# A change to a kernel

A Trainium2 kernel in raw Bass. Each change is traced through the code before it is run; then its result is given, and at the end why.

## The inputs

From the reference program:

~~~python
kernel_name = 'mk_perceiver_d2_seqx_r2_6d8007'
~~~

The reference program's inputs, by name, type and shape:

~~~text
x: float32 [32, 32, 512]
ctx_1024: float32 [32, 257, 512]
L0_xattn_Wq: float32 [512, 512]
L0_xattn_bq: float32 [512]
L0_xattn_Wk: float32 [512, 512]
L0_xattn_bk: float32 [512]
L0_xattn_Wv: float32 [512, 512]
L0_xattn_bv: float32 [512]
L0_attn_ln_gamma: float32 [512]
L0_attn_ln_beta: float32 [512]
L0_attn_w_qkv: float32 [3072, 512]
L0_attn_w_out: float32 [512, 1024]
L0_attn_b_out: float32 [512]
L0_ffn_gate_w: float32 [16, 512]
L0_ffn_gate_bias: float32 [16]
L0_ffn_w1: float32 [16, 256, 512]
L0_ffn_w2: float32 [16, 512, 256]
L0_ffn_w3: float32 [16, 256, 512]
L0_ffn_ws1: float32 [256, 512]
L0_ffn_ws2: float32 [512, 256]
L0_ffn_ws3: float32 [256, 512]
L1_xattn_W_Q: float32 [512, 512]
L1_xattn_b_Q: float32 [512]
L1_xattn_W_K: float32 [512, 512]
L1_xattn_b_K: float32 [512]
L1_xattn_W_V: float32 [512, 512]
L1_xattn_b_V: float32 [512]
L1_xattn_W_O: float32 [512, 512]
L1_xattn_b_O: float32 [512]
L1_attn_wq: float32 [512, 64]
L1_attn_wk: float32 [512, 64]
L1_attn_wv: float32 [512, 64]
L1_attn_fcq_w: float32 [64, 1024]
L1_attn_fcq_b: float32 [1024]
L1_attn_fck_w: float32 [64, 1024]
L1_attn_fck_b: float32 [1024]
L1_attn_fcv_w: float32 [64, 1024]
L1_attn_fcv_b: float32 [1024]
L1_attn_fco_w: float32 [1024, 512]
L1_attn_fco_b: float32 [512]
L1_ffn_w12: float32 [8, 2048, 512]
L1_ffn_w3: float32 [8, 512, 1024]
L1_ffn_gate_w: float32 [8, 512]
~~~

## The kernel

This version passes the check below. Parts that the changes do not touch are left out, as marked.

~~~python
from contextlib import ExitStack
import numpy as np
import concourse.bass as bass
from concourse import mybir
F32 = mybir.dt.float32
F32R = mybir.dt.float32r
U32 = mybir.dt.uint32
ALU = mybir.AluOpType
ACT = mybir.ActivationFunctionType
AX_X = mybir.AxisListType.X
P = 128
B, NQ, D = 32, 32, 512
S = 257
SE = 258
T = B * NQ
NT = T // P
SEQ = P // NQ
DC = D // P
# ... lines 19 to 21 left out
HH = 8
# ... lines 23 to 28 left out
LEAD = 2
# ... lines 30 to 32 left out
F_SIZE, R_SIZE = 74 * 256, 69 * 256
# ... lines 34 to 37 left out
        self.engine, self.sem, self.done, self.turn, self.k, self.per = engine, sem, 0, 0, 0, 0
# ... lines 39 to 61 left out
def build(nc, d, out):
    with ExitStack() as ctx:
        def sb(name, shape, dt=F32):
            return ctx.enter_context(nc.sbuf_tensor(name, shape, dt))
        layer_sems = []
        def sem(name):
            layer_sems.append(nc.alloc_semaphore(name=name))
            return layer_sems[-1]
# ... lines 70 to 82 left out
        ident = sb("ident", [P, P])
# ... lines 84 to 87 left out
        banks = ctx.enter_context(nc.psum_tensor("banks", [P, 8, 512], F32))
        ones, earlier = sb("ones", [P, P], F32R), sb("earlier", [P, P], F32R)
        def mm3(psum, lh, ll, rh, rl, first=True, last=True):
            pe.matmul(psum, lh, rh, start=first, stop=False)
            pe.matmul(psum, lh, rl, start=False, stop=False)
            return pe.matmul(psum, ll, rh, start=False, stop=last)
# ... lines 94 to 100 left out
        def layer_norm(tag, affine=None, ahead=None, keep=None):
# ... lines 102 to 122 left out
            with nc.Block() as block:
# ... lines 124 to 134 left out
                def _(eng):
# ... lines 136 to 144 left out
                    if affine:
                        links.link(dve.tensor_tensor(var2, moments[:, :, 1], rstd[:], ALU.mult))
                        dve.tensor_tensor(var2, var2, rstd[:], ALU.mult).then_inc(s_mom, 1)
                        eng.wait_ge(s_root, 2)
                        links.link(dve.reciprocal(rstd2, root))
                        links.link(dve.tensor_tensor(rstd[:], rstd[:], rstd2, ALU.mult))
                        eng.wait_ge(affine[2], 32)
                    else:
                        dve.scalar_tensor_tensor(offset, moments[:, :, 0], -1.0, rstd[:], ALU.mult, ALU.mult).then_inc(s_off, 1)
                    def normalise(n):
                        wait_free(eng, n)
                        mean, r = moments[:, n, 0:1], rstd[:, n:n + 1]
                        if affine:
                            links.link(dve.scalar_tensor_tensor(xn[n % LX], x[:, n, :], mean, gain, ALU.subtract, ALU.mult))
                            ins = dve.scalar_tensor_tensor(xn[n % LX], xn[n % LX], r, shift, ALU.mult, ALU.add)
                        else:
                            ins = dve.tensor_scalar(xn[n % LX], x[:, n, :], mean, r, ALU.subtract, ALU.mult)
# ... lines 162 to 173 left out
                def _(eng):
# ... lines 175 to 189 left out
                    for n in range(NT):
                        eng.wait_ge(s_turned, n + 1)
                        act.activation(xh[:, :, n * P:(n + 1) * P], chunks(banks[:, n % L, :]), ACT.Copy).then_inc(s_hi, 1)
# ... lines 193 to 200 left out
                def _(eng):
                    for n in range(NT):
# ... lines 203 to 205 left out
                        for c in range(DC):
                            ins = pe.transpose(banks[:, n % L, c * P:(c + 1) * P], xn[n % LX][:, c * P:(c + 1) * P], ident[:])
                        ins.then_inc(s_turned, 1)
        def split_programs(tag, weights, staging):
# ... lines 210 to 213 left out
            def load(eng, which=range(len(weights))):
                for k in which:
# ... lines 216 to 218 left out
            def high(eng, which=range(len(weights))):
                for k in which:
                    eng.wait_ge(s_ld[k], 16)
                    act.activation(weights[k][0], staging[k % slots], ACT.Copy).then_inc(s_hi[k], 1)
            def low(eng, which=range(len(weights))):
                for k in which:
# ... lines 225 to 231 left out
        def gain_loads(eng=None):
            if eng is None:
# ... lines 234 to 238 left out
        def cross_one_head():
# ... lines 240 to 245 left out
            ct = [[f.take(DC, S) for _ in range(SEQ)], None]
            cl = [f.take(D) for _ in range(2)]
            f3 = f.at
            cn = [[Area(fa, F_SIZE, f2 + 2 * D * j).take(2, D) for j in range(SEQ)], None]
            u_row, away = f.take(D), f.take(D)
            n_area = Area(na, N_SIZE)
# ... lines 252 to 258 stand in the diff
                sem(f"xa_{n}") for n in ("x_loaded", "ident_made", "biases", "wq_loaded", "wk_loaded", "wv_loaded"))
            s_qh, s_kh, s_vh, s_ql, s_kl, s_vl = (
                sem(f"xa_{n}") for n in ("wq_high", "wk_high", "wv_high", "wq_low", "wk_low", "wv_low"))
            s_parts, s_bb, s_ur, s_urk, s_bbm, s_tk = (
                sem(f"xa_{n}") for n in ("bias_parts", "bias_product", "u_row", "u_row_kept", "bias_sum", "through_k"))
            s_fold, s_mh, s_ml, s_links0, s_links1 = (
                sem(f"xa_{n}") for n in ("folded", "m_high", "m_low", "links0", "links1"))
            s_mom, s_root, s_xn, s_turned, s_hi, s_lo, s_mm, s_out = (
                sem(f"xa_{n}") for n in ("moments", "root", "normed", "turned", "high", "low", "product", "taken"))
# ... lines 268 to 278 stand in the diff
            wv, r_values = (r.take(DC, D), r.take(DC, D)), r.at
            m = r.take(DC, D), r.take(DC, D)
            with nc.sbuf_tensor("ra_fold", [P, R_FOLD], F32R) as ra2:
                r = Area(ra2, R_FOLD)
                wq, wk = (r.take(DC, D), r.take(DC, D)), (r.take(DC, D), r.take(DC, D))
                bq_parts, bk_wide = r.take(DC, 2), (r.take(DC, P), r.take(DC, P))
                with nc.Block() as block:
                    @block.sync
                    def _(eng):
                        eng.dma_start(staging[0], columns(d["L0_xattn_WqT"])).then_inc(s_wq, 16)
                        eng.dma_start(staging[1], columns(d["L0_xattn_WkT"])).then_inc(s_wk, 16)
# ... lines 290 to 298 stand in the diff
                    def _(eng):
                        pool.memset(ident[:], 0.0).then_inc(s_id, 1)
                        pool.memset(epst[:], LN_EPS)
                        pool.memset(plain, 1.0).then_inc(s_id, 1)
                        eng.wait_ge(s_id, 2)
                        pool.affine_select(out=ident[:], in_=ident[:], compare_op=ALU.not_equal, fill=1.0,
# ... lines 305 to 311 left out
                    def _(eng):
# ... lines 313 to 316 left out
                        act.activation(wq[0], staging[0], ACT.Copy).then_inc(s_qh, 1)
                        eng.wait_ge(s_wk, 16)
                        act.activation(wk[0], staging[1], ACT.Copy).then_inc(s_kh, 1)
                        eng.wait_ge(s_ur, 1)
                        act.activation(u_row, banks[:, 0, :], ACT.Copy).then_inc(s_urk, 1)
                        for c in range(DC):
# ... lines 323 to 326 left out
                            act.activation(m[0][:, c, :], banks[:, MB + c, :], ACT.Copy).then_inc(s_mh, 1)
                        for n in range(NT):
                            eng.wait_ge(s_turned, n + 1)
                            act.activation(xh[:, :, n * P:(n + 1) * P], chunks(banks[:, n % L, :]), ACT.Copy).then_inc(s_hi, 1)
                        eng.wait_ge(s_wv, 16)
                        act.activation(wv[0], staging[2], ACT.Copy).then_inc(s_vh, 1)
                    @block.vector
                    def _(eng):
# ... lines 335 to 345 left out
                        dve.tensor_tensor(product, bq, bk, ALU.mult).then_inc(s_parts, 1)
                        eng.wait_ge(s_qh, 1)
                        dve.tensor_tensor(wq[1], staging[0], wq[0].bitcast(F32), ALU.subtract).then_inc(s_ql, 1)
                        eng.wait_ge(s_kh, 1)
                        dve.tensor_tensor(wk[1], staging[1], wk[0].bitcast(F32), ALU.subtract).then_inc(s_kl, 1)
# ... lines 351 to 358 left out
                        def normalise(n):
                            if n >= L:
                                eng.wait_ge(s_turned, n - L + 1)
                            dve.tensor_scalar(xn[n % L], x[:, n, :], moments[:, n, 0:1], rstd[:, n:n + 1], ALU.subtract,
                                              ALU.mult).then_inc(s_xn, 1)
# ... lines 364 to 379 left out
                    def _(eng):
                        eng.wait_ge(s_ql, 1)
# ... lines 382 to 388 left out
                        eng.wait_ge(s_kl, 1)
# ... lines 390 to 395 left out
                        def turn(n):
# ... lines 397 to 399 left out
                            for c in range(DC):
                                ins = pe.transpose(banks[:, n % L, c * P:(c + 1) * P], xn[n % L][:, c * P:(c + 1) * P], ident[:])
# ... lines 402 to 417 left out
            with nc.sbuf_tensor("fa_cross", [P, F_CROSS], F32) as fa2:
                f = Area(fa2, F_CROSS)
                ct[1] = [f.take(DC, S) for _ in range(SEQ)]
                cn[1] = [f.take(2, D) for _ in range(SEQ)]
                with nc.Block() as block:
# ... lines 423 to 429 stand in the diff
                        eng.wait_ge(s_tk, 1)
                        links.link(dve.reduce_sum(through_k, banks[:, MB + 3, 0:2 * DC].rearrange("p (c k) -> p c k", k=2), AX_X))
                        for j, (h, c) in enumerate(jobs):
                            eng.wait_ge(s_mm, j + 1)
# ... lines 434 to 437 left out
                            links.link(dve.scalar_tensor_tensor(away, x[:, j, :], moments[:, j, 0:1], u_row, ALU.subtract,
                                                                ALU.mult))
                            links.link(dve.reduce_sum(shift[:, j:j + 1], away, AX_X))
                        links.link(dve.tensor_tensor(shift, shift, rstd[:], ALU.mult))
# ... lines 442 to 459 left out
                pr = [f.take(S) for _ in range(2)]
                pt = [f.take(3, P) for _ in range(2)]
                own, last = f.take(SEQ), [f.take(SEQ) for _ in range(2)]
# ... lines 463 to 468 stand in the diff
                with nc.Block() as block:
                    @block.sync
                    def _(eng):
                        gain_loads(eng)
                        with eng.Fori(0, NT // 2 - 1) as i:
# ... lines 474 to 482 stand in the diff
                        eng.wait_ge(s_own, 1)
                        pool.affine_select(out=own, in_=own, compare_op=ALU.is_ge, fill=0.0, base=0,
                                           pattern=[[-NQ, SEQ]], channel_multiplier=1).then_inc(s_own, 1)
                        eng.wait_ge(s_own, 2)
                        pool.affine_select(out=own, in_=own, compare_op=ALU.is_gt, fill=0.0, base=NQ,
                                           pattern=[[NQ, SEQ]], channel_multiplier=-1).then_inc(s_own, 1)
                    @block.scalar
                    def _(eng):
                        def q_tile(n, u):
                            eng.wait_ge(s_sc, SEQ * n + SEQ)
                            act.activation(qg[u], qp[:, :, bass.ts(n, P)], ACT.Copy).then_inc(s_qg, 1)
                        def exps(n, u):
                            eng.wait_ge(s_bias, n + 1)
                            act.activation(pr[u], banks[:, u, 0:S], ACT.Exp, bias=bias[:, u:u + 1], scale=scale,
                                           accum_out=rs[:, u:u + 1]).then_inc(s_exp, 1)
# ... lines 498 to 513 stand in the diff
                    def _(eng):
                        links = Links(eng, s_links)
                        eng.sem_inc(s_pt, LEAD)
                        eng.sem_inc(s_a, LEAD)
                        eng.sem_inc(s_al, 1)
                        eng.sem_inc(s_xa, 1)
                        def softmax_top(n, u):
# ... lines 521 to 524 left out
                            dve.tensor_scalar(bias[:, u:u + 1], top[:, u:u + 1], sh, -scale, ALU.subtract,
                                              ALU.mult).then_inc(s_bias, 1)
                        def last_p(n, u):
                            eng.wait_ge(s_exp, n + 1 + LEAD)
                            dve.tensor_scalar(last[u], own, pr[u][:, S - 1:S], None, ALU.mult).then_inc(s_last, 1)
# ... lines 530 to 544 stand in the diff
                            dve.tensor_tensor(x[:, n, :], x[:, n, :], a[u], ALU.add).then_inc(s_xa, 1)
                            row_statistics(eng, s_xa, n + 2, s_passed, n)
                        links.enter(0, 4)
                        softmax_top(0, 0)
# ... lines 549 to 573 left out
                    def _(eng):
                        eng.sem_inc(s_sc, 2 * SEQ)
                        eng.sem_inc(s_pv, SEQ)
                        def scores(n, u, k):
                            eng.wait_ge(s_qg, n + 1)
                            eng.wait_ge(s_exp, n + 1)
                            for j in range(SEQ):
                                eng.wait_ge(s_ctxT[u][j], 16 * k + 16)
                            for c in range(DC):
                                for j in range(SEQ):
                                    ins = pe.matmul(banks[NQ * j:NQ * j + NQ, u, 0:S], qg[u][:, c, NQ * j:NQ * j + NQ],
                                                    ct[u][j][:, c, :], start=c == 0, stop=c == DC - 1)
                                    if c == DC - 1:
# ... lines 587 to 606 stand in the diff
                                        ins.then_inc(s_pv, 1)
                        def turn_a(n, u):
                            eng.wait_ge(s_a, n + 1 + LEAD)
                            eng.wait_ge(s_al, n + 1)
                            for c in range(DC):
                                ins = pe.transpose(banks[:, 6, c * P:(c + 1) * P], a[u][:, c * P:(c + 1) * P], ident[:])
                            ins.then_inc(s_at, 1)
                        def values(n, u):
                            eng.wait_ge(s_al, n + 2)
                            eng.wait_ge(s_xa, n + 1)
                            for c in range(DC):
                                ins = mm3(banks[:, 7, :], at[u][0][:, c, :], at[u][1][:, c, :], wv[0][:, c, :],
# ... lines 619 to 634 stand in the diff
                        p_ctx(NT - 1, 1, NT // 2 - 1)
                        values(NT - 2, 0)
                        turn_a(NT - 1, 1)
                        values(NT - 1, 1)
        def self_attention(tag, low_rank):
# ... lines 640 to 645 left out
            mask, ss = f.take(HH, NQ), [f.take(HH, NQ) for _ in range(2)]
# ... lines 647 to 674 left out
            def constants(eng):
                for u in range(2):
                    pool.memset(pb[u], 0.0)
                if not low_rank:
# ... lines 679 to 681 left out
                    for j in range(SEQ):
                        eng.wait_ge(s_c, j + 1)
                        m = mask[NQ * j:NQ * j + NQ]
                        pool.affine_select(out=m, in_=m, compare_op=ALU.is_ge, fill=0.0, base=0,
                                           pattern=[[0, HH], [-1, NQ]], channel_multiplier=1).then_inc(s_c, 1)
                    eng.wait_ge(s_c, SEQ + 1)
            if low_rank:
              with nc.Block() as block:
# ... lines 690 to 698 left out
                def _(eng):
                    for j, (h, k) in enumerate(jobs):
                        eng.wait_ge(s_mm, j + 1)
                        own = slice(0, DH if k else P)
                        act.activation((rqk, rv)[k][0][own, h * HALF:(h + 1) * HALF], banks[own, j, :],
                                       ACT.Copy).then_inc(s_hi, 1)
# ... lines 705 to 761 left out
        def half_of_heads(tag, low_rank, hh, scale, HD, EC, bo, pb, mask, ss, bqc, bkc, rqk, rv, buffers, programs,
# ... lines 763 to 824 left out
            sh, ex, pt = ([f.take(HH, NQ) for _ in range(2)] for _ in range(3))
            mx, sums, rinv = (f.take(2, HH) for _ in range(3))
# ... lines 827 to 842 left out
            def there(n):
                return not isinstance(n, int) or n < NT
            with nc.Block() as block:
# ... lines 846 to 870 left out
                def _(eng):
                    def qk_tile(n, u):
                        eng.wait_ge(s_s, n + 1)
                        act.activation(qg[u], qt[:, :, bass.ts(n, P)], ACT.Copy)
                        act.activation(kg[u], kt[:, :, bass.ts(n, P)], ACT.Copy).then_inc(s_qk, 1)
                    def exps(n, u):
                        eng.wait_ge(s_sh, n + 1)
                        act.activation(ex[u], sh[u], ACT.Exp, scale=scale).then_inc(s_ex, 1)
                    def keep_v(n, u):
                        eng.wait_ge(s_v, n + 1 + LEAD)
                        eng.wait_ge(s_o, n + 1)
                        act.activation(vg[u], chunks(banks[:, 4 * u, :]), ACT.Copy).then_inc(s_vg, 1)
                    def o_high(n, u):
                        eng.wait_ge(s_o, n + 1 + LEAD)
                        act.activation(ot[u][0], chunks(banks[:, 4 * u + 3, :]), ACT.Copy).then_inc(s_oh, 1)
                    def step(n, u):
# ... lines 887 to 889 left out
                        if there(n + 2):
                            exps(n + 2, u)
# ... lines 892 to 895 left out
                    def blocks(n, u):
                        eng.wait_ge(s_tr, n + 1)
                        for j in range(SEQ):
                            rows = slice(NQ * j, NQ * j + NQ)
                            ins = act.activation(pb[u][rows, :, rows], pt[u][rows], ACT.Copy)
# ... lines 901 to 903 left out
                    exps(0, 0)
                    exps(1, 1)
# ... lines 906 to 913 left out
                def _(eng):
                    links = Links(eng, s_links)
                    eng.sem_inc(s_xa, LEAD)
                    def shifted(n, u):
                        bs = banks[:, 4 * u + 1:4 * u + 3, 0:EC * NQ].rearrange("p k (h t) -> p k h t", h=EC)
                        def by_bank(ap):
                            return ap.rearrange("p (k h) t -> p k h t", k=2)
                        eng.wait_ge(s_s, n + 1 + LEAD)
# ... lines 922 to 929 left out
                        dve.tensor_tensor(by_bank(sh[u]), source, tops.unsqueeze(3).to_broadcast([P, 2, EC, NQ]),
# ... lines 931 to 935 left out
                    def turned(n, u):
                        eng.wait_ge(s_ex, n + 1)
                        links.link(dve.reduce_sum(sums[:, u, :], ex[u], AX_X))
                        links.link(dve.reciprocal(rinv[:, u, :], sums[:, u, :]))
                        links.link(dve.tensor_tensor(ex[u], ex[u], rinv[:, u, :].unsqueeze(2).to_broadcast([P, HH, NQ]),
                                                     ALU.mult))
                        dve.transpose(pt[u].rearrange("p h t -> p (h t)"), ex[u].rearrange("p h t -> p (h t)")).then_inc(s_tr, 1)
                    def add(n, u):
# ... lines 944 to 947 left out
                        if hh:
                            row_statistics(eng, s_xa, n + 1 + LEAD, s_passed, n)
# ... lines 950 to 963 left out
                def _(eng):
                    eng.sem_inc(s_s, LEAD)
                    eng.sem_inc(s_v, LEAD)
                    eng.sem_inc(s_o, LEAD)
                    def scores(n, u):
                        eng.wait_ge(s_qk, n + 1)
                        eng.sem_inc(s_began, 1)
                        for c in range(EC):
                            for j in range(SEQ):
                                own = slice(NQ * j, NQ * j + NQ)
                                for k in range(2):
                                    rows = slice(DH * k, DH * k + DH)
                                    ins = pe.matmul(banks[own, 4 * u + 1 + k, c * NQ:(c + 1) * NQ],
# ... lines 977 to 1015 left out
        class Plan:
# ... lines 1017 to 1045 left out
            def place(self, n):
                e, q = divmod(n, self.units)
# ... lines 1048 to 1058 left out
        def routing(tag, plan, norm, w):
# ... lines 1060 to 1078 left out
            def compare(links, v, n, dst):
# ... lines 1080 to 1086 left out
                links.link(dve.tensor_tensor(b4, b4, tri[:, 0:n, 0:n].unsqueeze(1).to_broadcast([P, NT, n, n]),
                                             ALU.mult))
# ... lines 1089 to 1101 left out
            def gate_highs(eng, which):
                if which:
                    eng.wait_ge(s_ld, 32 if layer == 0 else 16)
                    act.activation(gate_high, gate, ACT.Copy).then_inc(s_gate, 1)
# ... lines 1106 to 1123 left out
            with nc.Block() as block:
# ... lines 1125 to 1128 left out
                def _(eng):
                    eng.wait_ge(s_mm, 1)
                    act.activation(logits[0:E].rearrange("e (h t) -> e h t", h=NHALF), banks[0:E, 4:4 + NHALF, :],
                                   ACT.Copy).then_inc(s_act, 1)
# ... lines 1133 to 1140 left out
                def _(eng):
                    links = Links(eng, s_links)
                    eng.wait_ge(s_tri, 2)
                    if layer == 0:
# ... lines 1145 to 1149 left out
                        links.link(dve.tensor_scalar(gk, gm, -1.0, FAR, ALU.add, ALU.mult))
                        s4 = sel.rearrange("p t (g e) -> p t g e", g=G0)
                        shape = [P, NT, G0, E // G0]
                        links.link(dve.tensor_tensor(s4, s4, gm.unsqueeze(3).to_broadcast(shape), ALU.mult))
# ... lines 1154 to 1164 left out
                    else:
                        eng.wait_ge(s_act, 2)
                        eng.wait_ge(s_kept, 1)
                        links.link(dve.tensor_tensor(lg, kept.bitcast(F32), sc, ALU.mult))
                        links.link(dve.reduce_sum(sm, lg, AX_X))
                        links.link(dve.reciprocal(mx, sm))
                        links.link(dve.tensor_tensor(t1, lg, mx.unsqueeze(2).to_broadcast([P, NT, E]), ALU.mult))
                        weight = t1
                    for k in range(K):
                        ins = dve.scalar_tensor_tensor(choice_weight[:, k, :, :], rank, float(k), weight, ALU.is_equal, ALU.mult)
# ... lines 1175 to 1214 left out
        def experts(tag, plan, w, to=None):
# ... lines 1216 to 1280 left out
            with nc.Block() as block:
# ... lines 1282 to 1332 left out
                def _(eng):
                    def weights_high(n):
                        if n < R:
                            raw, s_landed, count = plan.raw(n)
                            eng.wait_ge(s_landed, count)
                            act.activation(ring(n)[0], raw, ACT.Copy).then_inc(s_hi, 1)
                    def load_rows(j):
                        if j < plan.routed:
                            eng.dma_start(xt[j % 2], plan.sorted[j * P:(j + 1) * P, :]).then_inc(s_rows[j % 2], 16)
                    def rows_high(j):
                        if j < plan.routed:
                            eng.wait_ge(s_turned, j + 1)
                            act.activation(gh[j % 2], chunks(banks[:, XB, :]), ACT.Copy).then_inc(s_xh, 1)
                            load_rows(j + 2)
                    def keep_y(i):
                        kind, j = tiles[i]
                        if kind == "routed":
# ... lines 1350 to 1352 left out
                            act.activation(ys[j % 2], banks[:, YB + i % 2, :], ACT.Copy).then_inc(s_kept, 1)
# ... lines 1354 to 1401 left out
                def _(eng):
# ... lines 1403 to 1407 left out
                    def tables(eng):
# ... lines 1409 to 1440 left out
                        for h in range(plan.offsets):
                            links.link(dve.tensor_tensor(chosen, tile_end,
                                                         plan.rank_offset[:, h, 0:E].unsqueeze(1).to_broadcast(shape), ALU.mult))
# ... lines 1444 to 1464 left out
                    for i, (kind, j) in enumerate(tiles):
                        for q in range(U):
# ... lines 1467 to 1470 left out
                            dve.tensor_tensor(hf[b], banks[:, HB + b, P:2 * P], sg[b], ALU.mult).then_inc(s_hf, 1)
# ... lines 1472 to 1492 left out
                def _(eng):
                    eng.sem_inc(s_y, U)
                    def turn(j):
# ... lines 1496 to 1498 left out
                        for c in range(DC):
                            cols = slice(c * P, (c + 1) * P)
                            ins = pe.transpose(banks[:, XB, cols], xt[j % 2][:, cols], ident[:])
                        ins.then_inc(s_turned, 1)
                    class Weights:
# ... lines 1504 to 1514 left out
                        def part(self, q, low, at, n):
                            base = self.at[q // plan.group]
                            start = q % plan.group * UNIT + low * 3 * D + at
                            if isinstance(base, int):
                                return weights[:, base + start:base + start + n]
                            return weights[:, bass.ds(base + start, n)]
                    def up(i, q, wt, which):
                        kind, j = tiles[i]
                        n = U * i + q
                        if 0 in which:
# ... lines 1525 to 1529 left out
                        for c in which:
# ... lines 1531 to 1537 left out
                        if DC - 1 in which:
                            ins.then_inc(s_h, 1)
                    def turn_h(n, q):
# ... lines 1541 to 1543 left out
                        pe.transpose(banks[:, TB + q % 2, 0:P], hf[q % 2], ident[:]).then_inc(s_ht, 1)
# ... lines 1545 to 1589 left out
        def cross_heads():
# ... lines 1591 to 1594 left out
            own, spread, diag, v_last = f.take(4), f.take(P), f.take(NQ), f.take(DC, B)
            qg = [f.take(DC, NQ) for _ in range(2)]
# ... lines 1597 to 1613 left out
            with nc.Block() as block:
# ... lines 1615 to 1647 left out
                def _(eng):
                    eng.wait_ge(s_b, 96)
                    for j, job in enumerate(jobs):
                        eng.wait_ge(s_mm, j + 1)
                        if job is None:
                            dve.reduce_sum(diag, ident[:].rearrange("p (h q) -> p q h", h=4), AX_X)
# ... lines 1654 to 1661 left out
                def _(eng):
                    eng.wait_ge(s_w[0], 1)
                    for j, job in enumerate(jobs):
                        if j >= NB:
                            eng.wait_ge(s_out, j - NB + 1)
                        if job is None:
# ... lines 1668 to 1683 left out
            p_last = [f.take(DC, NQ) for _ in range(2)]
            o_last = f.take(DC, NQ)
            pr = [f.take(DC, SE) for _ in range(2)]
            pt, ot = f.take(2, D), f.take(DC, P)
            mx, bias, rs, rinv = (f.take(2, DC) for _ in range(4))
# ... lines 1689 to 1691 left out
            (s_ch, s_cl, s_kp, s_vp, s_k, s_v, s_qb, s_sc, s_bias, s_ex, s_rinv, s_pn, s_t, s_ta, s_td, s_pv,
# ... lines 1693 to 1700 left out
            with nc.Block() as block:
# ... lines 1702 to 1709 left out
                def _(eng):
                    eng.sem_inc(s_cl, LEAD)
# ... lines 1712 to 1714 left out
                    def step(m, u, after):
                        eng.wait_ge(s_sc, m + 1)
                        pool.tensor_copy(qg[u], qt[:, :, bass.ts(m, NQ)]).then_inc(s_qb, 1)
# ... lines 1718 to 1720 left out
                        pool.tensor_tensor(pr[u][:, :, 0:S], pr[u][:, :, 0:S],
                                           rinv[:, u, :].unsqueeze(2).to_broadcast([P, DC, S]),
                                           ALU.mult).then_inc(s_pn, 1)
                        eng.wait_ge(s_pn, m + 1)
                        eng.sem_inc(s_norm, 1)
                        shape = [P, DC, NQ]
                        pool.tensor_tensor(p_last[u], diag.unsqueeze(1).to_broadcast(shape),
                                           pr[u][:, :, S - 1:S].to_broadcast(shape), ALU.mult).then_inc(s_pl, 1)
# ... lines 1729 to 1736 left out
                def _(eng):
                    def ctx_high(half, n, u):
                        eng.wait_ge(s_ld[u], 16 * half + 16)
                        if not (isinstance(n, int) and n < LEAD):
                            eng.wait_ge(s_vp, 2 * n)
                        act.activation(cx[u][0], stg[u], ACT.Copy).then_inc(s_ch, 1)
# ... lines 1743 to 1749 left out
                    def exps(m, u):
                        eng.wait_ge(s_bias, m + 1)
                        for c in range(DC):
                            ins = act.activation(pr[u][:, c, 0:S], banks[:, SC + c, 0:S], ACT.Exp,
                                                 bias=bias[:, u, c:c + 1], scale=scale, accum_out=rs[:, u, c:c + 1])
                        ins.then_inc(s_ex, 1)
                    def keep_p(n):
                        eng.wait_ge(s_t, 2 * n + 1)
                        act.activation(pt[:, 0, :], banks[:, T0, :], ACT.Copy).then_inc(s_ta, 1)
                    def step(g, j, after, after2):
# ... lines 1760 to 1765 left out
                        if after:
                            exps(n + 1, (j + 1) % 2)
                    def tile_out(g):
                        eng.wait_ge(s_o, SEQ * g + (SEQ + 1))
                        eng.wait_ge(s_y, g + 1)
                        act.activation(oh, ot, ACT.Copy).then_inc(s_oh, 1)
# ... lines 1772 to 1775 left out
                    exps(0, 0)
# ... lines 1777 to 1784 left out
                def _(eng):
                    links = Links(eng, s_links)
                    def keep_v(m, u):
                        for k in range(2):
                            eng.wait_ge(s_vp, 2 * m + (k + 1 + LEAD))
                            if k == 0:
                                eng.wait_ge(s_pv, m + 1)
                            dve.tensor_tensor(v[u][:, k, :], banks[:, k, :], bvb, ALU.add).then_inc(s_v, 1)
                    def tops(m, u):
                        eng.wait_ge(s_sc, m + 1 + LEAD)
                        links.link(dve.reduce_max(mx[:, u, :], banks[:, SC:SC + DC, 0:S], AX_X))
                        dve.tensor_scalar(bias[:, u, :], mx[:, u, :], -scale, None, ALU.mult).then_inc(s_bias, 1)
                    def sums(m, u):
                        eng.wait_ge(s_ex, m + 1)
                        dve.reciprocal(rinv[:, u, :], rs[:, u, :]).then_inc(s_rinv, 1)
                    def step(g, j, after):
# ... lines 1801 to 1804 left out
                        dve.tensor_copy(pt[:, 1, :], banks[:, T1, :]).then_inc(s_td, 1)
                        eng.wait_ge(s_bc, n + 1)
                        dve.tensor_tensor(o_last, banks[:, 0, 0:P].rearrange("p (c q) -> p c q", c=DC),
                                          v_last[:, :, bass.ds(n, 1)].to_broadcast([P, DC, NQ]), ALU.mult).then_inc(s_ol1, 1)
# ... lines 1809 to 1811 left out
                        eng.wait_ge(s_pv, n + 1 + LEAD)
# ... lines 1813 to 1815 left out
                        dve.tensor_tensor(ot[:, :, NQ * j:NQ * j + NQ], o, o_last, ALU.add).then_inc(s_o, 1)
# ... lines 1817 to 1839 left out
                def _(eng):
                    eng.sem_inc(s_vp, 2)
                    eng.sem_inc(s_y, 1)
                    eng.sem_inc(s_sc, LEAD)
                    eng.sem_inc(s_pv, LEAD)
                    def keys_values(m, u, before=None):
                        eng.wait_ge(s_cl, m + 1 + LEAD)
                        if not (isinstance(m, int) and m == 0):
# ... lines 1848 to 1857 left out
                        if before is not None:
# ... lines 1859 to 1866 left out
                    def scores(m, u):
                        eng.wait_ge(s_qb, m + 1)
                        eng.wait_ge(s_k, DC * m + DC)
                        if not (isinstance(m, int) and m == 0):
# ... lines 1871 to 1879 left out
                    def turn(g, j, after):
# ... lines 1881 to 1885 left out
                        for k in range(2):
                            for c in range(DC):
                                ins = pe.transpose(banks[:, (T0, T1)[k], c * P:(c + 1) * P],
                                                   pr[u][:, c, k * P:(k + 1) * P], ident[:])
# ... lines 1890 to 1895 left out
                    def p_v(g, j):
# ... lines 1897 to 1900 left out
                        for i in range(DC):
                            for k in range(2):
                                for c in range(DC):
                                    own, cols = slice(XD * c, XD * c + XD), slice(i * P + XD * c, i * P + XD * c + XD)
                                    ins = pe.matmul(banks[own, T1, i * NQ:(i + 1) * NQ], v[u][:, k, cols], pt[:, k, cols],
                                                    start=k == 0, stop=k == 1)
                        ins.then_inc(s_pv, 1)
# ... lines 1908 to 1932 left out
        for part in ("AB", "C", "DE", "F"):
            if not set(part) & set(d.get("stages", "ABCDEF")):
                continue
            with ExitStack() as stack:
                def area(name, shape, dt=F32):
                    return stack.enter_context(nc.sbuf_tensor(f"{name}_{part}", shape, dt))
                if part in ("C", "F"):
# ... lines 1940 to 1945 left out
                    with ExitStack() as opening:
                        xh, xl = ((stack if part == "C" else opening).enter_context(
                            nc.sbuf_tensor(f"{name}_{part}", [P, DC, T], F32R)) for name in ("xh", "xl"))
# ... lines 1949 to 1951 left out
                    with nc.sbuf_tensor(f"weights_{part}", [P, plan.slots * UNIT], F32R) as weights:
# ... lines 1953 to 1957 left out
                else:
                    xh, xl = (area(name, [P, DC, T], F32R) for name in ("xh", "xl"))
                    fa, na = area("fa", [P, F_SIZE]), area("na", [P, N_SIZE])
                    if part == "AB":
                        with nc.sbuf_tensor("ra_cross", [P, R_CROSS], F32R) as ra1:
# ... lines 1963 to 1978 left out
def layouts(i):
# ... lines 1980 to 1983 left out
            return w.reshape(-1, P, DC, P).transpose(0, 3, 2, 1)
        dn = t(down).reshape(-1, P, D)
        both = np.stack([up(up1), up(up2)], axis=3).reshape(-1, P, 2 * D)
        return np.ascontiguousarray(np.concatenate([both, dn], axis=2))
# ... lines 1988 to 1994 stand in the diff
        "L0_xattn_WkT": t(i["L0_xattn_Wk"]),
        "L0_xattn_WqT": t(i["L0_xattn_Wq"]),
        "L0_attn_w_qkvT": t(i["L0_attn_w_qkv"]),
# ... lines 1998 to 2020 left out
def kernel(**inputs):
# ... lines 2022 to 2030 left out
    return r.results[0]["out_x"].reshape(B, NQ, D)
~~~

## The check

Each version is built for the chip and then run in the instruction-level simulator with its race detector on. The run must end, and the outputs must be finite and agree with the reference within bounds. A version can fail by a data race, a semaphore race, a deadlock, NaN or inf, wrong values, a read of memory that it has not written, or a refusal by the build. The simulator fills memory that was never written with NaN and refuses most reads of bytes that still belong to an earlier tile.

## Change 1, to the kernel above

~~~diff
--- before.py
+++ after.py
@@ -252,7 +252,6 @@
             xn = [n_area.take(D) for _ in range(4)]
             root = n_area.take(NT)
             s_ctxT = [[sem(f"xa_ctxT{u}{j}") for j in range(SEQ)] for u in range(2)]
-            s_ctx = [[sem(f"xa_ctx{u}{j}") for j in range(SEQ)] for u in range(2)]
             s_cl = [sem(f"xa_last_rows{u}") for u in range(2)]
             s_sc, s_pv = sem("xa_scores"), sem("xa_pv")
             s_x, s_id, s_b, s_wq, s_wk, s_wv = (
@@ -268,11 +267,8 @@
             def load_turned(eng, n, u):
                 for j in range(SEQ):
                     eng.dma_start(ct[u][j], d["ctxT"][SEQ * n + j]).then_inc(s_ctxT[u][j], 16)
-            def load_rows(eng, n, u):
+            def load_last(eng, n, u):
                 eng.dma_start(cl[u][0:SEQ, :], d["ctxLast"][bass.ds(SEQ * n, SEQ), :]).then_inc(s_cl[u], 16)
-                for j in range(SEQ):
-                    eng.dma_start(cn[u][j], d["ctx"][SEQ * n + j, 0:2 * P, :]
-                                  .rearrange("(k p) e -> p k e", p=P)).then_inc(s_ctx[u][j], 16)
             jobs = [(h, c) for h in range(NHALF) for c in range(DC)]
             L, MB = 4, 4
             r = Area(ra1, R_CROSS)
@@ -290,9 +286,7 @@
                         eng.dma_start(x[:], d["x"].rearrange("(t p) d -> p t d", p=P)).then_inc(s_x, 16)
                         eng.dma_start(staging[2], columns(d["L0_xattn_Wv"])).then_inc(s_wv, 16)
                         load_turned(eng, 0, 0)
-                        eng.wait_ge(s_ql, 1)
-                        eng.wait_ge(s_kl, 1)
-                        load_rows(eng, 0, 0)
+                        load_last(eng, 0, 0)
                         eng.wait_ge(s_x, 16)
                         eng.wait_ge(s_b, 48)
                     @block.gpsimd
@@ -423,7 +417,7 @@
                     @block.sync
                     def _(eng):
                         load_turned(eng, 1, 1)
-                        load_rows(eng, 1, 1)
+                        load_last(eng, 1, 1)
                     @block.vector
                     def _(eng):
                         links = Links(eng, s_links1)
@@ -463,6 +457,8 @@
                 a = [f.take(D) for _ in range(2)]
                 mx, top, bias, rs, rinv = (f.take(2) for _ in range(5))
                 s_passed, s_own, s_last = (sem(f"xa_{n}") for n in ("passed", "own", "p_last"))
+                s_nt, s_nk = sem("xa_rows_turned"), sem("xa_rows_kept")
+                ROWS = 2 * SEQ
                 (s_qg, s_bias, s_exp, s_tp, s_pt, s_a, s_at, s_ah, s_al, s_o, s_xa, s_links) = (
                     sem(f"xa_{n}") for n in ("q_tile", "bias", "exp", "p_turned", "p_kept", "a_kept",
                                              "a_turned", "a_high", "a_low", "out", "x_added", "links"))
@@ -474,9 +470,10 @@
                             for u in range(2):
                                 n = 2 * i + u
                                 eng.wait_ge(s_sc, SEQ * n + 3 * SEQ)
+                                eng.wait_ge(s_nt, ROWS * n + ROWS)
                                 load_turned(eng, n + 2, u)
                                 eng.wait_ge(s_pv, SEQ * n + 2 * SEQ)
-                                load_rows(eng, n + 2, u)
+                                load_last(eng, n + 2, u)
                     @block.gpsimd
                     def _(eng):
                         pool.memset(own, 1.0).then_inc(s_own, 1)
@@ -498,16 +495,29 @@
                         def a_high(n, u):
                             eng.wait_ge(s_at, n + 1)
                             act.activation(at[u][0], chunks(banks[:, 6, :]), ACT.Copy).then_inc(s_ah, 1)
+                        def keep_rows(n, u, which):
+                            for g in which:
+                                eng.wait_ge(s_nt, ROWS * n + (g + 1))
+                                if g == 0 and not (isinstance(n, int) and n < 2):
+                                    eng.wait_ge(s_pv, SEQ * n)
+                                act.activation(cn[u][g // 2][:, g % 2, :], banks[:, (3, 5)[g % 2], :],
+                                               ACT.Copy).then_inc(s_nk, 1)
                         eng.sem_inc(s_exp, LEAD)
                         q_tile(0, 0)
                         q_tile(1, 1)
+                        keep_rows(0, 0, range(0, 4))
                         exps(0, 0)
+                        keep_rows(0, 0, range(4, ROWS))
                         exps(1, 1)
+                        keep_rows(1, 1, range(ROWS))
                         with act.Fori(0, NT // 2 - 1) as i:
                             for u in range(2):
-                                q_tile(2 * i + u + 2, u)
-                                exps(2 * i + u + 2, u)
+                                n = 2 * i + u + 2
+                                q_tile(n, u)
+                                keep_rows(n, u, range(0, 4))
+                                exps(n, u)
                                 a_high(2 * i + u, u)
+                                keep_rows(n, u, range(4, ROWS))
                         a_high(NT - 2, 0)
                         a_high(NT - 1, 1)
                     @block.vector
@@ -530,15 +540,15 @@
                         def keep_p(n, u):
                             eng.wait_ge(s_tp, n + 1)
                             dve.reciprocal(rinv[:, u:u + 1], rs[:, u:u + 1])
-                            dve.tensor_copy(pt[u][:, 0:2, :], banks[:, 2 + u, 0:2 * P].rearrange("p (k t) -> p k t", k=2))
-                            dve.tensor_copy(pt[u][0:SEQ, 2, :], banks[0:SEQ, 2 + u, 2 * P:3 * P]).then_inc(s_pt, 1)
+                            dve.tensor_copy(pt[u][:, 0:2, :], banks[:, 2, 0:2 * P].rearrange("p (k t) -> p k t", k=2))
+                            dve.tensor_copy(pt[u][0:SEQ, 2, :], banks[0:SEQ, 2, 2 * P:3 * P]).then_inc(s_pt, 1)
                         def a_low(n, u):
                             eng.wait_ge(s_ah, n + 1)
                             dve.tensor_tensor(at[u][1], chunks(banks[:, 6, :]), at[u][0].bitcast(F32),
                                               ALU.subtract).then_inc(s_al, 1)
                         def keep_a(n, u):
                             eng.wait_ge(s_pv, SEQ * n + 2 * SEQ)
-                            dve.tensor_scalar(a[u], banks[:, 4 + u, :], rinv[:, u:u + 1], None, ALU.mult).then_inc(s_a, 1)
+                            dve.tensor_scalar(a[u], banks[:, 4, :], rinv[:, u:u + 1], None, ALU.mult).then_inc(s_a, 1)
                         def add(n, u):
                             eng.wait_ge(s_o, n + 1)
                             links.link(dve.tensor_tensor(a[u], banks[:, 7, :], bv, ALU.add))
@@ -587,20 +597,30 @@
                                         ins.then_inc(s_sc, 1)
                         def turn_p(n, u):
                             eng.wait_ge(s_last, n + 1)
-                            eng.wait_ge(s_pt, n + 1)
+                            eng.wait_ge(s_pt, n + LEAD)
                             for k in range(2):
-                                pe.transpose(banks[:, 2 + u, k * P:(k + 1) * P], pr[u][:, k * P:(k + 1) * P], ident[:])
-                            pe.transpose(banks[0:SEQ, 2 + u, 2 * P:3 * P], last[u], ident[:]).then_inc(s_tp, 1)
+                                pe.transpose(banks[:, 2, k * P:(k + 1) * P], pr[u][:, k * P:(k + 1) * P], ident[:])
+                            pe.transpose(banks[0:SEQ, 2, 2 * P:3 * P], last[u], ident[:]).then_inc(s_tp, 1)
+                        def turn_rows(n, u, which, loaded=None):
+                            for g in which:
+                                j, k = divmod(g, 2)
+                                if loaded is not None and k == 0:
+                                    eng.wait_ge(s_ctxT[u][j], 16 * loaded + 16)
+                                if not (isinstance(n, int) and ROWS * n + g < 2):
+                                    eng.wait_ge(s_nk, ROWS * n + (g - 1))
+                                for c in range(DC):
+                                    ins = pe.transpose(banks[:, (3, 5)[k], c * P:(c + 1) * P],
+                                                       ct[u][j][:, c, k * P:(k + 1) * P], ident[:])
+                                ins.then_inc(s_nt, 1)
                         def p_ctx(n, u, i):
                             eng.wait_ge(s_pt, n + 1 + LEAD)
-                            eng.wait_ge(s_a, n + 1)
+                            eng.wait_ge(s_a, n + LEAD)
                             eng.wait_ge(s_cl[u], 16 * i + 16)
-                            for j in range(SEQ):
-                                eng.wait_ge(s_ctx[u][j], 16 * i + 16)
-                            pe.matmul(banks[:, 4 + u, :], pt[u][0:SEQ, 2, :], cl[u][0:SEQ, :], start=True, stop=False)
+                            eng.wait_ge(s_nk, ROWS * n + ROWS)
+                            pe.matmul(banks[:, 4, :], pt[u][0:SEQ, 2, :], cl[u][0:SEQ, :], start=True, stop=False)
                             for k in range(2):
                                 for j in range(SEQ):
-                                    ins = pe.matmul(banks[NQ * j:NQ * j + NQ, 4 + u, :],
+                                    ins = pe.matmul(banks[NQ * j:NQ * j + NQ, 4, :],
                                                     pt[u][:, k, NQ * j:NQ * j + NQ], cn[u][j][:, k, :],
                                                     start=False, stop=k == 1)
                                     if k == 1:
@@ -619,16 +639,24 @@
                                           wv[1][:, c, :], c == 0, c == DC - 1)
                             ins.then_inc(s_o, 1)
                         scores(0, 0, 0)
+                        turn_rows(0, 0, range(0, 4))
                         scores(1, 1, 0)
+                        turn_rows(0, 0, range(4, ROWS))
                         turn_p(0, 0)
+                        turn_rows(1, 1, range(0, 2))
                         p_ctx(0, 0, 0)
+                        turn_rows(1, 1, range(2, ROWS))
                         with pe.Fori(0, NT // 2 - 1) as i:
                             for u in range(2):
                                 n = 2 * i + u + 1
+                                turn_rows(n + 1, u, range(0, 2), i + 1)
                                 scores(n + 1, u, i + 1)
                                 turn_p(n, 1 - u)
+                                turn_rows(n + 1, u, range(2, 4))
                                 turn_a(n - 1, u)
+                                turn_rows(n + 1, u, range(4, 6))
                                 p_ctx(n, 1 - u, i + u)
+                                turn_rows(n + 1, u, range(6, ROWS))
                                 values(n - 1, u)
                         turn_p(NT - 1, 1)
                         turn_a(NT - 2, 0)
@@ -1988,7 +2016,6 @@
     ctx = i["ctx_1024"]
     a = {
         "x": i["x"].reshape(T, D),
-        "ctx": ctx,
         "ctxT": t(ctx).reshape(B, DC, P, S).transpose(0, 2, 1, 3),
         "ctxLast": ctx[:, S - 1, :],
         "ctxLastT": ctx[:, S - 1, :].T.reshape(DC, P, B).transpose(1, 0, 2),
~~~

### Trace

1. The hunks in order.
- Hunk 1 drops the semaphores `s_ctx`.
- Hunk 2: `load_rows` becomes `load_last`, whose DMA writes only `cl[u]`.
- Hunk 3: the prologue loses the waits on `s_ql` and `s_kl`.
- Hunk 4: for tile 1, `load_last` loads `cl[1]` only.
- Hunk 5 adds `s_nt`, `s_nk` and `ROWS = 8`.
- Hunk 6: the sync loop gains a wait on `s_nt`.
- Hunk 7: ScalarE gets `keep_rows`, copying banks 3/5 to `cn`.
- Hunk 8: `keep_p` reads bank 2 and `keep_a` reads bank 4.
- Hunk 9: `turn_p` uses bank 2, `p_ctx` uses bank 4, and `turn_rows` transposes `ct` into banks 3/5.
- Hunk 10 gives the TensorE order.
- Hunk 11 drops the host input `"ctx"`.
Constants: NT=8, SEQ=4, DC=4, LEAD=2.

2. Does `turn_rows` produce the same values that the DMA brought? `ctxT` is `t(ctx).reshape(B, DC, P, S).transpose(0, 2, 1, 3)`, so `ct[j][p, c, s]` = ctx[s, c*128+p]. Transposing `ct[u][j][:, c, k*P:(k+1)*P]` into columns c*128.. gives partition s, column c*128+p, which is ctx[k*128+s, :]. The old DMA had `(k p) e -> p k e`, the same layout. The columns reach 255 of 257. Source, `ident`, bank and `cn` are all F32; 512 columns fill one bank; ScalarE may read PSUM and write SBUF. With g = 2j+k, `cn[u][g // 2][:, g % 2, :]` matches `divmod(g, 2)`. The values agree.

3. Are banks 3 and 5 handed over correctly? Call T = 8n+g. Writing T waits `s_nk >= T-1`, so copy T-2 (index T-2, count T-1) is finished, and T-2 used the same bank since 8 is even. T=0 and T=1 skip the wait, being first users. T=8 waits 7; T=16 waits 15; T=63 waits 62. `keep_rows` waits `s_nt >= T+1`, incremented on the last of the four transposes; matmuls complete in program order. No collision in 3/5.

4. Banks 2 and 4 are now single. `s_pt` starts at 2 and `keep_p(n)` brings it to n+3. `turn_p(n)` waits n+2, which needs `keep_p(n-1)`; n=0 waits 2, already met. `s_a` likewise: `p_ctx(n)` waits n+2, meaning `keep_a(n-1)` is done. `pt[u]` is rewritten by `keep_p(n)` after `s_tp`, and `turn_p(n)` comes after `p_ctx(n-2)` on TensorE. Banks in use are 0,1 scores; 2 p; 3,5 rows; 4 product; 6 turned a; 7 values. All are disjoint.

5. Is `cn[u]` overwritten while still read? Tile n at g=0 waits `s_pv >= 4n`. `s_pv` starts at 4 and `p_ctx(m)` brings it to 4m+8; m=n-2 gives exactly 4n. For n=2 that is 8, for n=7 it is 28. Later g follow on the same queue. The reader `p_ctx(n)` waits `s_nk >= 8n+8`. Ordered on both sides.

6. Is `ct[u]` reloaded too early? Sync waits `s_sc >= 4n+12` (scores(n) complete, start 8) and `s_nt >= 8n+8` (all eight groups of tile n). Both reader groups are covered. In the loop, `turn_rows(n+1, u, .., i+1)` waits 16(i+1)+16; tile 2 is the second load of buffer 0, so 32 is right, and tile 3 is the second of buffer 1, also 32. Prologue calls with `loaded=None` follow `scores(0..)` and `scores(1..)`, which waited on every j. The next load into a slot starts only after the present one is consumed, so increments do not mix.

7. Do the removed waits on `s_ql` and `s_kl` leave a race on `cl[0]`? They protected something in `fa` read by the weight lows, i.e. `staging[0]` and `staging[1]`. `cn[0]` is placed by hand at `f2 + 2 * D * j`, 4096 floats in total, which equals two staging buffers of 2048. `cl` comes from `f.take` directly after `ct[0]`, and `ct[0]` was already loaded without these waits. The line placing `staging` is left out, so this rests on the printed placement; it points to `cn[0]` alone being the overlay. `cn[0]` is now written only in the third block, past the ends of two blocks, later than before.

8. Deadlock, prologue. TensorE: scores(0), rows(0; 0-3), scores(1), rows(0; 4-7), turn_p(0), rows(1; 0-1), p_ctx(0), rows(1; 2-7). ScalarE: q(0), q(1), keep(0; 0-3), exps(0), keep(0; 4-7), exps(1), keep(1; all). rows(0; 4-7) wait `s_nk` 3..6: 3 and 4 come before exps(0), 5 and 6 after it, and exps(0) needs only scores(0) and VectorE's first top. turn_p(0) needs last_p(0), after exps(0). rows(1; 0-1) wait 7 and 8, copies (0; 6,7), fine. p_ctx(0) waits 8. Should VectorE do last_p(1) before keep_p(0), exps(1) needs only scores(1) and copies of tile 0, all fed before turn_p(0). rows(1; 2-7) wait for copies after exps(1). It advances.

9. Deadlock, first loop trip, n=1, u=0. rows(2; 0-1) wait `s_nk` 15,16, given by keep(1). The load of tile 2 needs `s_sc` 12 and `s_nt` 8, both past. scores(2) needs q_tile(2), which ScalarE runs before keep(2; ..). keep(2; 0) needs `s_pv` 8 from p_ctx(0), past. keep(2; 2-3) needs rows after turn_p(1); turn_p(1) needs last_p(1) and keep_p(0), neither of which needs exps(2). turn_a(0) needs keep_a(0). rows(2; 4-5) wait 19,20, copies 2 and 3, before exps(2). p_ctx(1) needs keep_p(1); even if VectorE runs last_p(2) first, exps(2) depends on rows up to 3, already issued. rows(2; 6-7) wait 21,22, copies g=4,5 after exps(2) and a_high(0).

10. Could the order of VectorE's left-out calls put softmax_top(2) behind add(0), which needs values(0), behind rows(2; 6-7)? In the passing code a_high(0) already followed exps(2), and values(0) needs a_low(0); such an order would have hung there too. The new waits therefore add no cycle through it.

11. Second half of the first trip, and the last trip. n=2, u=1: rows(3; 0-1) wait 23,24 from keep(2; 6-7), whose rows came before values(0). keep(3; 0) needs `s_pv` 12 from p_ctx(1), issued earlier. Last trip n=6: rows(7), p_ctx(6, 0, 3) waits `s_cl[0]` 64, four loads (tiles 0,2,4,6), correct. After the loop p_ctx(7) waits `s_nk` 64, met by keep(7; 7). Sync's n=5 waits `s_nt` 48 and `s_pv` 28, both reached.

12. `cl[u]`: reload waits `s_pv >= 4n+8`, p_ctx(n) done. Host `"ctx"`: no printed line still reads `d["ctx"]`; the loads in `cross_heads` are left out. Keys and values there contract over the feature axis on partitions, which `ctxT` serves. Semaphore count falls by six; SBUF does not grow.

13. Weighing: the riskiest new access is ScalarE's write of `cn[u]`, closed by `eng.wait_ge(s_pv, SEQ * n)` and by `eng.wait_ge(s_nk, ROWS * n + ROWS)` at the reader. Remaining doubt sits in the unseen place of `staging`, the VectorE call order and unseen uses of `ctx`. The forecast is that the version passes.

Verdict before the run: it passes the check (chance of passing: 88 in 100).

### Result

The version passed the check. It also gave the right result on a Trainium2 chip.

## Why change 1 passed

A near version deadlocked:

~~~text
DeadlockException: Deadlock detected!
simulate(): machine quiescent with 6 timeline(s) still parked — deadlock:
  Core 0: PE waits for ACT, ACT waits for PE.
  The program has branches, so an instruction said to be still to come may never run.
  Core 0: PE is stuck at I-1156 (EventSemaphore): xa_q_tile (Sem148) is 2 and must be >= 3. ACT I-728 (Activation, kernel.py:490) would add 1, but comes 6 instructions after I-712, where ACT is stuck; 1 more instruction would add to it.
[cut]
~~~

From that version to this one:

~~~diff
--- before.py
+++ after.py
@@ -514,7 +514,6 @@
                             for u in range(2):
                                 n = 2 * i + u + 2
-                                keep_rows(n, u, range(0, 2))
                                 q_tile(n, u)
-                                keep_rows(n, u, range(2, 4))
+                                keep_rows(n, u, range(0, 4))
                                 exps(n, u)
                                 a_high(2 * i + u, u)
@@ -603,7 +602,9 @@
                                 pe.transpose(banks[:, 2, k * P:(k + 1) * P], pr[u][:, k * P:(k + 1) * P], ident[:])
                             pe.transpose(banks[0:SEQ, 2, 2 * P:3 * P], last[u], ident[:]).then_inc(s_tp, 1)
-                        def turn_rows(n, u, which):
+                        def turn_rows(n, u, which, loaded=None):
                             for g in which:
                                 j, k = divmod(g, 2)
+                                if loaded is not None and k == 0:
+                                    eng.wait_ge(s_ctxT[u][j], 16 * loaded + 16)
                                 if not (isinstance(n, int) and ROWS * n + g < 2):
                                     eng.wait_ge(s_nk, ROWS * n + (g - 1))
@@ -649,6 +650,6 @@
                             for u in range(2):
                                 n = 2 * i + u + 1
+                                turn_rows(n + 1, u, range(0, 2), i + 1)
                                 scores(n + 1, u, i + 1)
-                                turn_rows(n + 1, u, range(0, 2))
                                 turn_p(n, 1 - u)
                                 turn_rows(n + 1, u, range(2, 4))
~~~

The easiest break is the loop's hand-off between TensorE and ScalarE. Each queue is in order, so a wait must not sit ahead of the instruction that the other queue needs in order to meet it.

In the near version ScalarE ran `keep_rows(n, u, range(0, 2))` before `q_tile(n, u)`, while TensorE ran `scores(n + 1, u, i + 1)` before `turn_rows(n + 1, u, range(0, 2))`. For tile 2, `scores` waits `s_qg` >= 3. The message shows TensorE there: `xa_q_tile` is 2, and the Activation I-728 that would add 1 comes after I-712, where ACT is stuck. The message does not print I-712's semaphore. It is likely `xa_rows_turned` at 17, which only the transposes behind `scores` can raise.

Here `q_tile(n, u)` comes first, and its wait `s_sc` >= 12 is met by `scores(0, 0, 0)`. TensorE also turns rows 0 and 1 before `scores`; their waits, `s_nk` 15 and 16, are met by tile 1's copies. By the code either move alone breaks this cycle (not run).

The TensorE move puts a read of `ct[u][j]` ahead of the waits in `scores`, so `eng.wait_ge(s_ctxT[u][j], 16 * loaded + 16)` now guards it, with 32 for tile 2. The rule comes from the code's order and the message.

The trace in hindsight. The forecast was right. Step 9 decided it: it traced tile 2 and noted that `scores(2)` needs `q_tile(2)`, which ScalarE runs before the row copies, the very order that the near version lacked. Step 6 closed the early read of `ct` with 32. The recounted waits hold: 15 and 16, 19 to 22, 23 and 24, 62, 64. Step 7 rested on the left-out placement of `staging`, step 10 on the unseen VectorE call order, and step 12 on unseen uses of `d["ctx"]`. The pass settles these for the simulator, and the right result on the chip agrees.

To carry over. When a change adds a two-way hand-off between two in-order engine queues, walk one loop trip on both and check that no wait precedes the instruction that the other queue needs to satisfy it. If a read moves ahead of the code that waited for its load, check that it carries that wait itself.
